# A change to a kernel

A Trainium2 kernel in raw Bass. Each change is traced through the code before it is run; then its result is given, and at the end why.

## The inputs

From the reference program:

~~~python
kernel_name = 'mk_xattn_ffn_d1_seqx_r2_a49de9'
~~~

The reference program's inputs, by name, type and shape:

~~~text
x: float32 [2, 2048, 512]
ctx_768: float32 [2, 77, 384]
L0_xattn_Wq: float32 [512, 512]
L0_xattn_Wk: float32 [384, 512]
L0_xattn_Wv: float32 [384, 512]
L0_xattn_Wo: float32 [512, 512]
L0_xattn_bo: float32 [512]
L0_ffn_gate_w: float32 [8, 512]
L0_ffn_w1: float32 [8, 512, 2048]
L0_ffn_w2: float32 [8, 2048, 512]
~~~

## The kernel

This version passes the check below. Parts that the changes do not touch are left out, as marked.

~~~python
import concourse.bass as bass
from concourse import mybir
from concourse.alu_op_type import AluOpType as ALU
from contextlib import ExitStack
F32 = mybir.dt.float32
F32R = mybir.dt.float32r
BF16 = mybir.dt.bfloat16
U32 = mybir.dt.uint32
ACT = mybir.ActivationFunctionType
AX = mybir.AxisListType
P = 128
B, S, D = 2, 2048, 512
H, HD = 8, 64
J, CK = 77, 384
E, F = 8, 2048
CAP = 2 * S // E
KD, KC, KF = D // P, CK // P, F // P
HJ = H * J
HALF = HJ // 2
MAIN, REST = 6 * J, 2 * J
PAIR = 2 * J
CH = [(c * P, min(P, HJ - c * P)) for c in range(-(-HJ // P))]
NCH = len(CH)
WC = NCH * P
TPB = 2
NT = S // P
NBLK = B * NT // TPB
COLS = B * E
CT = CAP // P
EPS = 1e-5
CAND = 3
ROUNDS = 15
NV = 5
def xattn_expert_choice(nc, x, ctx, wq, wk, wv, wo, bo, gate_w, w1, w2, out):
    xn2_rows = nc.dram_tensor("xn2_rows", (B * S, D), F32, kind="Internal").ap()
# ... lines 36 to 40 left out
    with top:
        def sb(scope, name, shape, dt=F32):
            return scope.enter_context(nc.sbuf_tensor(name, shape, dt))
        def sem(name):
            return top.enter_context(nc.semaphore(name))
# ... lines 46 to 60 left out
        XB = sb(top, "XB", [P, 2, TPB, D])
        XN = sb(top, "XN", [P, TPB, D])
# ... lines 63 to 71 left out
        ps = top.enter_context(nc.psum_tensor("ps", [P, 8, 512], F32))
# ... lines 73 to 99 left out
        G, GF = 4, KF // 4
# ... lines 101 to 105 left out
        AH = sb(attn, "AH", [P, B, KD, HJ], F32R)
        AL = sb(attn, "AL", [P, B, KD, HJ], F32R)
        BH = sb(attn, "BH", [P, B, NCH, D], F32R)
        BL = sb(attn, "BL", [P, B, NCH, D], F32R)
# ... lines 110 to 123 left out
        CONSTS = 9
# ... lines 125 to 136 left out
        def fold_bufs(n):
            kind, b, c = folds[n]
            pair = ps[:, 2 * (n % 4):2 * (n % 4) + 2, :]
            if kind == "A":
                src = pair[:, :, 0:HALF]
                hi, lo = (t[:, b, c, :].rearrange("p (h j) -> p h j", h=2) for t in (AH, AL))
            else:
                src = pair[:, 0, :]
                hi, lo = BH[:, b, c, :], BL[:, b, c, :]
            return src, hi, lo
        d_x = [sem(f"d_x{i}") for i in range(2)]
        d_xr = [sem(f"d_xr{i}") for i in range(2)]
        d_x1 = [sem(f"d_x1{i}") for i in range(2)]
        d_xn2 = [sem(f"d_xn2{i}") for i in range(2)]
        (v_st1, v_mv1, g_ve1, g_rs1, g_nb1, a_xn, p_xT, a_xTh, v_xTl, p_s, v_max, v_nmax, a_exp, v_rec, g_prob,
         p_pT, a_tails, v_tails, a_pTh, v_pTl, p_o, g_xr, v_x1, v_st2, v_mv2, g_ve2, g_rs2, g_nb2, a_xn2, p_xn2T,
         a_xn2T, p_g, v_gmax, v_gsub, a_gexp, v_gsum, v_grec, v_gate) = (sem(n) for n in (
             "v_st1 v_mv1 g_ve1 g_rs1 g_nb1 a_xn p_xT a_xTh v_xTl p_s v_max v_nmax a_exp v_rec g_prob "
             "p_pT a_tails v_tails a_pTh v_pTl p_o g_xr v_x1 v_st2 v_mv2 g_ve2 g_rs2 g_nb2 a_xn2 p_xn2T a_xn2T p_g "
             "v_gmax v_gsub a_gexp v_gsum v_grec v_gate").split())
        def sp_setup(sp):
            sp.dma_start(ctx_sb[:], ctx.rearrange("b j c -> j b c")).then_inc(d_ctx, 16)
# ... lines 159 to 191 left out
        def pe_setup(pe):
# ... lines 193 to 228 left out
            for n, (kind, b, c) in enumerate(folds):
# ... lines 230 to 236 left out
                else:
                    lo, hi = c * P, (c + 1) * P
                    ts = [t for t in range(KD) if t * PAIR < hi and (t + 1) * PAIR > lo]
                    for t in ts:
                        last = nc.tensor.matmul(ps[:, 2 * (n % 4), :], vx[:, b, t, lo:hi], wo_sb[:, t, :],
                                                start=(t == ts[0]), stop=(t == ts[-1]))
                last.then_inc(p_fold, 1)
        def act_setup(act):
            act_normalise(act, XB[:, 0], rs1, nb1, XN, g_nb1, a_xn, 0)
            act_xTh(act, 0)
            for n in range(len(folds)):
                act.wait_ge(p_fold, n + 1)
                src, hi, _ = fold_bufs(n)
                nc.scalar.activation(hi, src, ACT.Copy).then_inc(e_hi, 1)
        def dve_setup(dve):
# ... lines 252 to 262 left out
            for m, (dst, step, bank) in enumerate(((kx, 0, 2), (vx, PAIR, 4))):
# ... lines 264 to 266 left out
                for t in range(KD):
                    for h in range(2):
                        at = step * t + h * J
                        last = nc.vector.tensor_copy(
                            dst[h * HD:(h + 1) * HD, :, t, at:at + J],
                            ps[h * HD:(h + 1) * HD, bank + t // 2,
                               (t % 2) * B * J:(t % 2 + 1) * B * J].rearrange("p (b j) -> p b j", b=B))
# ... lines 274 to 286 left out
        XR = sb(tiles, "XR", [P, 2, TPB, D])
        PR = sb(tiles, "PR", [P, TPB, H, J])
        pTh = sb(tiles, "pTh", [P, TPB, NCH, P], F32R)
        pTl = sb(tiles, "pTl", [P, TPB, NCH, P], F32R)
        X1 = sb(tiles, "X1", [P, 2, TPB, D])
        XN2 = sb(tiles, "XN2", [P, 2, TPB, D])
        xn2T = sb(tiles, "xn2T", [P, TPB, D])
        st2 = sb(tiles, "st2", [P, TPB, 6])
        mv2 = sb(tiles, "mv2", [P, TPB, 2])
        rs2 = sb(tiles, "rs2", [P, TPB])
        ve2 = sb(tiles, "ve2", [P, TPB])
        nb2 = sb(tiles, "nb2", [P, TPB])
        nmax = sb(tiles, "nmax", [P, TPB, H])
        smax = sb(tiles, "smax", [P, TPB, H])
# ... lines 301 to 307 left out
        FIRST, LAST = -1, NBLK
        LOOP = (4, NBLK // B + 2)
        def steps(eng, body):
            for i in range(FIRST, LOOP[0]):
                body(i, i % 2, i // 2, lambda n: 0 <= n < NBLK)
            with eng.Fori(LOOP[0] // 2, LOOP[1] // 2, 1) as k:
                for u in range(2):
                    body(2 * k + u, u, k, lambda n: True)
            for i in range(LOOP[1], LAST + 1):
                body(i, i % 2, i // 2, lambda n: 0 <= n < NBLK)
        def transposed(i, has):
            return has(i + 1) and not at(i, -1)
        def tile_scores(t):
            return ps[:, 2 * t:2 * t + 2, 0:HALF].rearrange("p s (h j) -> p s h j", j=J)
        TAIL = CH[-1][1]
        tails = ps[0:TAIL, 1:3, HALF:HALF + P]
        gate_sc = ps[:, 3, HALF:HALF + TPB * E].rearrange("p (t e) -> p t e", e=E)
        gate_sc7 = ps[:, 7, 0:TPB * E].rearrange("p (t e) -> p t e", e=E)
        (s_init, s_bits, s_cand, s_hit, s_cnt, s_tot, s_kept, s_best, s_thr, s_link, s_mask, s_before, s_placed, s_vals, h_hot,
         h_used, h_found, h_fsum, h_idx) = (sem(n) for n in (
             "s_init s_bits s_cand s_hit s_cnt s_tot s_kept s_best s_thr s_link s_mask s_before s_placed s_vals h_hot "
             "h_used h_found h_fsum h_idx").split())
        SLOTS = 3
        GATED = NBLK // B + 2
        CHOICE = GATED + ROUNDS // SLOTS
        def at(i, n):
            return isinstance(i, int) and i == n
        def round_at(i, slot):
            if not isinstance(i, int):
                return None
            k = (i - GATED) * SLOTS + slot - (SLOTS - 1)
            return k if 0 <= k < ROUNDS else None
        def choice(bank):
            inside, sums = ps[:, bank, 128:128 + E * NT], ps[:, bank, 256:256 + E * NT]
            return inside, sums, ps[:, bank, 384:384 + E * CAND], ps[:, bank, 416:416 + NV * CT]
        BANK = (0, 7)
        def round_bank(b, k):
            return BANK[1] if b == 1 else 0 if k % SLOTS == 0 else 3
        chained = [0]
        def link(ins):
            chained[0] += 1
            ins.then_inc(s_link, 1)
            nc.vector.wait_ge(s_link, chained[0])
        def u32(t):
            return t[:].bitcast(U32)
        def spread(t):
            return t[:].unsqueeze(2).broadcast_to([P, E, NT])
        def each_cand(t):
            return t.unsqueeze(2).broadcast_to([P, E, CAND])
        def dve_narrow(dve, b, k):
            n = b * ROUNDS + k + 1
            counts = choice(round_bank(b, k))[2].rearrange("p (e m) -> p e m", m=CAND)
            dve.wait_ge(s_tot, n)
            nc.vector.scalar_tensor_tensor(out=kept[:], in0=counts, scalar=float(CAP), in1=cand[:],
                                           op0=ALU.is_ge, op1=ALU.mult).then_inc(s_kept, 1)
            dve.wait_ge(s_kept, n)
            nc.vector.tensor_reduce(best[:], kept[:], AX.X, ALU.max).then_inc(s_best, 1)
            dve.wait_ge(s_best, n)
            nc.vector.tensor_tensor(thr[:], thr[:], best[:], ALU.max).then_inc(s_thr, 1)
        def dve_round(dve, b, k):
            n = b * ROUNDS + k + 1
            if k == 0:
                dve.wait_ge(v_gate, (b + 1) * (NBLK // B))
                if b == 0:
                    nc.vector.memset(chain[:], 1.0)
                    link(nc.vector.memset(hit[:, 0, 0, 0:1], 0.0))
                    nc.vector.memset(chain[:, :, 0:1], 0.0)
                for m in range(CAND):
                    nc.vector.memset(bits[:, :, m:m + 1], 2.0 ** (32 * m - 95))
                nc.vector.memset(thr[:], 0.0).then_inc(s_init, 1)
                dve.wait_ge(s_init, b + 1)
            else:
                dve_narrow(dve, b, k - 1)
                dve.wait_ge(s_thr, n - 1)
                dve.wait_ge(s_bits, n - 1)
            nc.vector.tensor_tensor(u32(cand), each_cand(u32(thr)), u32(bits), ALU.bitwise_or).then_inc(s_cand, 1)
            dve.wait_ge(s_cand, n)
            shape = [P, E, CAND, NT]
            nc.vector.tensor_tensor(hit[:], probs[:, b].unsqueeze(2).broadcast_to(shape),
                                    cand[:].unsqueeze(3).broadcast_to(shape), ALU.is_ge).then_inc(s_hit, 1)
            nc.vector.tensor_scalar(u32(bits), u32(bits), 2, None, ALU.logical_shift_right).then_inc(s_bits, 1)
            dve.wait_ge(s_hit, n)
            with nc.allow_low_precision(reason="counts up to 16 are exact in bfloat16"):
                nc.vector.tensor_reduce(cnt[:], hit[:].rearrange("p e m t -> p (e m) t"), AX.X,
                                        ALU.add).then_inc(s_cnt, 1)
        def pe_round(pe, b, k):
            pe.wait_ge(s_cnt, b * ROUNDS + k + 1)
            nc.tensor.matmul(choice(round_bank(b, k))[2], ones_bf[:], cnt[:], start=True, stop=True).then_inc(s_tot, 1)
        def dve_masks(dve, b):
            dve_narrow(dve, b, ROUNDS - 1)
            dve.wait_ge(s_thr, (b + 1) * ROUNDS)
            nc.vector.tensor_tensor(tied[:], probs[:, b], spread(thr), ALU.is_equal)
            link(nc.vector.tensor_tensor(above[:], probs[:, b], spread(thr), ALU.is_gt))
            with nc.allow_low_precision(reason="counts up to 16 are exact in bfloat16"):
                nc.vector.tensor_reduce(cnt[:, 0:E], above[:], AX.X, ALU.add).then_inc(s_mask, 1)
        def pe_before(pe, b, m):
            pe.wait_ge(s_mask, 2 * b + m + 1)
            inside, sums, counts, _ = choice(BANK[b])
            if m == 0:
                nc.tensor.matmul(counts[:, 0:E], ones_bf[:], cnt[:, 0:E], start=True, stop=True)
            flat = (tied, chosen)[m][:].rearrange("p c t -> p (c t)")
            nc.tensor.matmul(inside, before_bf[:], flat, start=True, stop=True)
            nc.tensor.matmul(sums, ones_bf[:], flat, start=True, stop=True).then_inc(s_before, 1)
        def dve_places(dve, b, m):
            dve.wait_ge(s_before, 2 * b + m + 1)
            inside, sums, _, _ = choice(BANK[b])
            link(nc.vector.tensor_tensor_scan(run[:].rearrange("p c t -> p (c t)"),
                                              chain[:].rearrange("p c t -> p (c t)"), sums, 0.0, ALU.mult, ALU.add))
            link(nc.vector.tensor_tensor(run2[:], run[:], sums.rearrange("p (c t) -> p c t", t=NT), ALU.subtract))
            nc.vector.tensor_tensor(place[:], run2[:], inside.rearrange("p (c t) -> p c t", t=NT),
                                    ALU.add).then_inc(s_placed, 1)
            dve.wait_ge(s_placed, 2 * b + m + 1)
        def dve_chosen(dve, b):
            dve.wait_ge(s_before, 2 * b + 1)
            nc.vector.tensor_scalar(room[:], choice(BANK[b])[2][:, 0:E], -1.0, float(CAP), ALU.mult, ALU.add)
            dve_places(dve, b, 0)
            link(nc.vector.tensor_tensor(q1[:], place[:], spread(room), ALU.is_lt))
            link(nc.vector.tensor_tensor(q2[:], q1[:], tied[:], ALU.mult))
            nc.vector.tensor_tensor(chosen[:], q2[:], above[:], ALU.add).then_inc(s_mask, 1)
        def dve_gate_parts(b):
            prob = probs[:, b]
            link(nc.vector.tensor_copy(gp[0][:], prob))
            link(nc.vector.tensor_tensor(rest1[:], prob, gp[0][:], ALU.subtract))
            link(nc.vector.tensor_copy(gp[1][:], rest1[:]))
            link(nc.vector.tensor_tensor(rest2[:], rest1[:], gp[1][:], ALU.subtract))
            link(nc.vector.tensor_copy(gp[2][:], rest2[:]))
        def dve_rows(dve, b):
            link(nc.vector.tensor_scalar(q1[:], place[:], float(P), None, ALU.is_ge))
            link(nc.vector.scalar_tensor_tensor(out=q2[:], in0=place[:], scalar=float(2 * P), in1=q1[:],
                                                op0=ALU.is_ge, op1=ALU.add))
            link(nc.vector.scalar_tensor_tensor(out=quarter[:], in0=place[:], scalar=float(3 * P), in1=q2[:],
                                                op0=ALU.is_ge, op1=ALU.add))
            link(nc.vector.scalar_tensor_tensor(out=q1[:], in0=quarter[:], scalar=float(-P), in1=place[:],
                                                op0=ALU.mult, op1=ALU.add))
            link(nc.vector.scalar_tensor_tensor(out=q2[:], in0=q1[:], scalar=1.0, in1=chosen[:],
                                                op0=ALU.add, op1=ALU.mult))
            link(nc.vector.tensor_scalar(row[:, b], q2[:], -1.0, None, ALU.add))
        def dve_vals(b, e0, e1):
            n0, n1 = e0 * NT, e1 * NT
            shape = [P, n1 - n0, CT]
            def each(t):
                return t.unsqueeze(2).broadcast_to(shape)
            quarters = inq[:].rearrange("p c t q -> p (c t) q")[:, n0:n1, :]
            link(nc.vector.tensor_tensor(quarters, each(quarter[:].rearrange("p c t -> p (c t)")[:, n0:n1]),
                                         quarter_iota[:].unsqueeze(1).broadcast_to(shape), ALU.is_equal))
            numbers = [part_iota[:].broadcast_to([P, n1 - n0]), tile_iota[:, b].rearrange("p e t -> p (e t)")[:, n0:n1],
                       *(g[:].rearrange("p c t -> p (c t)")[:, n0:n1] for g in gp)]
            for v, number in enumerate(numbers):
                last = nc.vector.tensor_tensor(vals[:, b, e0:e1, :, v, :].rearrange("p c t q -> p (c t) q"),
                                               quarters, each(number), ALU.mult)
            last.then_inc(s_vals, 1)
# ... lines 459 to 462 left out
        def dve_one_hot(c):
            shape = [P, NT, P]
            nc.vector.tensor_tensor(hot[:], rows_flat[:, bass.ds(c * NT, NT)].unsqueeze(2).broadcast_to(shape),
                                    col_iota[:].unsqueeze(1).broadcast_to(shape), ALU.is_equal).then_inc(h_hot, 1)
        def pe_lookup(pe, c, bank):
            pe.wait_ge(h_hot, c + 1)
            for t in range(NT):
                last = nc.tensor.matmul(choice(bank)[3], hot[:, t, :],
                                        vals_flat[:, bass.ds(c * (NT * NV * CT) + t * NV * CT, NV * CT)],
                                        start=(t == 0), stop=(t == NT - 1))
            last.then_inc(h_used, 1)
        def dve_found(dve, c, bank):
            dve.wait_ge(h_used, c + 1)
            nc.vector.tensor_copy(found[:].rearrange("p v q -> p (v q)"), choice(bank)[3]).then_inc(h_found, 1)
            dve.wait_ge(h_found, c + 1)
            nc.vector.tensor_tensor(fsum[:], found[:, 2, :], found[:, 3, :], ALU.add).then_inc(h_fsum, 1)
            nc.vector.scalar_tensor_tensor(out=flat_idx[:, bass.ds(c * CT, CT)], in0=found[:, 1, :], scalar=float(P),
                                           in1=found[:, 0, :], op0=ALU.mult, op1=ALU.add)
            dve.wait_ge(h_fsum, c + 1)
            nc.vector.tensor_tensor(flat_gate[:, bass.ds(c * CT, CT)], fsum[:], found[:, 4, :],
                                    ALU.add).then_inc(h_idx, 1)
# ... lines 484 to 494 left out
        def passed(eng, sem, value):
            eng.wait_ge(sem, value)
            eng.sem_inc(f_passed, 1)
        def sp_weights(sp, i, e, g, wait):
            a, b = w1_g[e, :, :, g * GF * P:(g + 1) * GF * P], w2_g[e, :, g * GF:(g + 1) * GF, :]
            if wait:
                passed(sp, f_w2l, i * KF + (g - 1) * GF)
            sp.dma_start(w1_raw[:, g % 2], a).then_inc(f_raw[g % 2], 16)
            sp.dma_start(w2_raw[:, g % 2], b).then_inc(f_raw[g % 2], 16)
        def sp_attention(sp):
            def step(i, u, half, has):
# ... lines 506 to 512 left out
                for kind, n in lanes:
# ... lines 514 to 525 left out
                    else:
                        to1, to2, done = out_blk[n], xn2_blk[n], sp.snap(n + 1)
                        sp.wait_ge(v_x1, done)
                        sp.dma_start(to1, X1[:, u]).then_inc(d_x1[u], 16)
                        sp.wait_ge(a_xn2, done)
                        sp.dma_start(to2, XN2[:, u]).then_inc(d_xn2[u], 16)
            def has_(has, n):
                return has(n) if isinstance(n, int) else True
            def early(i, n, k):
                return n >= k if isinstance(n, int) else True
# ... lines 536 to 548 left out
        def pool_rstd(pool, mv, ve, rs, nb, ready, mid, scaled, done, used, n):
            pool.wait_ge(ready, n + 1)
            if not isinstance(n, int) or n > 0:
                pool.wait_ge(used, n)
            pool.tensor_tensor(nb[:], mv[:, :, 0], minus_c[:], ALU.mult)
            pool.tensor_tensor(ve[:], mv[:, :, 1], eps_c[:], ALU.add).then_inc(mid, 1)
            pool.wait_ge(mid, n + 1)
            pool.tensor_tensor(rs[:], ve[:], pow_c[:], ALU.pow).then_inc(scaled, 1)
            pool.wait_ge(scaled, n + 1)
            pool.tensor_tensor(nb[:], nb[:], rs[:], ALU.mult).then_inc(done, 1)
        def pool_gather(pool, i, first):
            if not first:
                passed(pool, f_rows, i * CT * 16)
            pool.wait_ge(h_idx, i + 1)
            pool.tensor_copy(gidx[:], flat_idx[:, bass.ds(i * CT, CT)]).then_inc(f_gidx, 1)
            passed(pool, f_gidx, i + 1)
            if first:
                pool.wait_ge(a_xn, NBLK)
                for u in range(2):
                    pool.wait_ge(d_xn2[u], 16 * NBLK // B // 2)
            else:
                passed(pool, f_tr, i * KD)
# ... lines 571 to 575 left out
        def pool_attention(pool):
            def step(i, u, half, has):
                if has(i - 1):
                    if at(i, 1):
                        pool.wait_ge(d_bo, 16 * TPB)
                    pool.wait_ge(d_xr[1 - u], 16 * half + 16 * u)
                    pool.tensor_tensor(XR[:, 1 - u], XR[:, 1 - u], bo_rows[:], ALU.add).then_inc(g_xr, 1)
                if at(i, NBLK):
                    pool_gather(pool, 0, True)
                if has(i - 2):
                    pool_rstd(pool, mv2, ve2, rs2, nb2, v_mv2, g_ve2, g_rs2, g_nb2, a_xn2, i - 2)
                if has(i + 2):
                    pool_rstd(pool, mv1, ve1, rs1, nb1, v_mv1, g_ve1, g_rs1, g_nb1, a_xn, i + 2)
# ... lines 589 to 594 left out
        def act_gate_exp(act, n):
            act.wait_ge(v_gsub, n + 1)
            nc.scalar.activation(gexp[:], gsub[:], ACT.Exp).then_inc(a_gexp, 1)
        def act_xn2T(act, n):
            act.wait_ge(p_xn2T, n + 1)
            nc.scalar.activation(xn2T[:], ps[:, 6:8, :], ACT.Copy).then_inc(a_xn2T, 1)
        def act_normalise(act, src, rs, nb, dst, ready, done, n):
            act.wait_ge(ready, n + 1)
            for t in range(TPB):
                last = nc.scalar.activation(dst[:, t, :], src[:, t, :], ACT.Identity, bias=nb[:, t:t + 1],
                                            scale=rs[:, t:t + 1])
            last.then_inc(done, 1)
        def act_xTh(act, n):
            act.wait_ge(p_xT, n + 1)
            nc.scalar.activation(xTh[:], ps[:, 6:8, :], ACT.Copy).then_inc(a_xTh, 1)
        def act_attention(act):
            def exp(i, t):
                act.wait_ge(v_nmax, 2 * i + t + 1)
                for h in range(H):
                    last = nc.scalar.activation(PR[:, t, h, :], tile_scores(t)[:, h // 4, h % 4, :], ACT.Exp,
                                                bias=nmax[:, t, h:h + 1], scale=HD ** -0.5,
                                                accum_out=ssum[:, t * H + h:t * H + h + 1])
                last.then_inc(a_exp, 1)
            def step(i, u, half, has):
                if has(i - 1):
                    act.wait_ge(p_pT, i)
                    nc.scalar.activation(pTh[0:TAIL, :, NCH - 1, :], tails, ACT.Copy).then_inc(a_tails, 1)
                    nc.scalar.activation(pTh[:, :, 0:NCH - 1, :],
                                         ps[:, 6:8, :].rearrange("p t (c q) -> p t c q", q=P),
                                         ACT.Copy).then_inc(a_pTh, 1)
                if has(i - 3):
                    act_gate_exp(act, i - 3)
                if has(i):
                    exp(i, 0)
                if transposed(i, has):
                    act_xTh(act, i + 1)
                if has(i - 2):
                    if not isinstance(i, int) or i >= 4:
                        act.wait_ge(d_xn2[u], 16 * half - 16)
                    act_normalise(act, X1[:, u], rs2, nb2, XN2[:, u], g_nb2, a_xn2, i - 2)
                if has(i):
                    exp(i, 1)
                if has(i + 2):
                    act_normalise(act, XB[:, u], rs1, nb1, XN, g_nb1, a_xn, i + 2)
                if has(i - 2):
                    act_xn2T(act, i - 2)
            steps(act, step)
        def stats(src, st, done):
            for t in range(TPB):
                last = nc.vector.bn_stats(st[:, t, :], src[:, t, :])
            last.then_inc(done, 1)
        def aggregate(st, mv, done):
            for t in range(TPB):
                last = nc.vector.bn_aggr(mv[:, t, :], st[:, t, :])
            last.then_inc(done, 1)
        def dve_gate_scores(dve, n, scores):
            dve.wait_ge(p_g, n + 1)
            nc.vector.tensor_reduce(gmax[:], scores, AX.X, ALU.max).then_inc(v_gmax, 1)
            dve.wait_ge(v_gmax, n + 1)
            nc.vector.tensor_tensor(gsub[:], scores, gmax[:].unsqueeze(2).broadcast_to([P, TPB, E]),
                                    ALU.subtract).then_inc(v_gsub, 1)
        def dve_gate(dve, n):
            dve.wait_ge(a_gexp, n + 1)
            nc.vector.tensor_reduce(gsum[:], gexp[:], AX.X, ALU.add).then_inc(v_gsum, 1)
            dve.wait_ge(v_gsum, n + 1)
            nc.vector.reciprocal(grec[:], gsum[:]).then_inc(v_grec, 1)
            dve.wait_ge(v_grec, n + 1)
            b, pair = n // (NBLK // B), n % (NBLK // B) if isinstance(n, int) else n & (NBLK // B - 1)
            flat = probs[:].rearrange("p b e t -> p (b e t)")
            for t in range(TPB):
                to = b * (E * NT) + pair * TPB + t
                last = nc.vector.tensor_scalar(flat[:, bass.ds(to, E, step=NT)], gexp[:, t, :],
                                               grec[:, t:t + 1], None, ALU.mult)
            last.then_inc(v_gate, 1)
        def dve_x1(dve, n, u, stored):
            dve.wait_ge(p_o, n + 1)
            dve.wait_ge(g_xr, n + 1)
            if stored is not None:
                dve.wait_ge(d_x1[u], stored)
            nc.vector.tensor_tensor(X1[:, u], ps[:, 4:6, :], XR[:, u], ALU.add).then_inc(v_x1, 1)
        def dve_xTl(dve, n):
            dve.wait_ge(a_xTh, n + 1)
            nc.vector.tensor_tensor(xTl[:], ps[:, 6:8, :], xTh[:].bitcast(F32), ALU.subtract).then_inc(v_xTl, 1)
        def dve_attention(dve):
            def maximum(i, t):
                dve.wait_ge(p_s, 2 * i + t + 1)
                nc.vector.tensor_reduce(smax[:, t, :].rearrange("p (s h) -> p s h", s=2), tile_scores(t),
                                        AX.X, ALU.max).then_inc(v_max, 1)
                dve.wait_ge(v_max, 2 * i + t + 1)
                nc.vector.tensor_scalar(nmax[:, t, :], smax[:, t, :], -HD ** -0.5, None,
                                        ALU.mult).then_inc(v_nmax, 1)
            def step(i, u, half, has):
                if round_at(i, 0) is not None:
                    dve_round(dve, 0, round_at(i, 0))
                if at(i, CHOICE + 1):
                    dve_places(dve, 0, 1)
                    dve_rows(dve, 0)
                if has(i - 1):
# ... lines 693 to 697 left out
                    nc.vector.tensor_tensor(pTl[:, :, 0:NCH - 1, :],
                                            ps[:, 6:8, :].rearrange("p t (c q) -> p t c q", q=P),
                                            pTh[:, :, 0:NCH - 1, :].bitcast(F32), ALU.subtract).then_inc(v_pTl, 1)
                if round_at(i, 1) is not None:
                    dve_round(dve, 0, round_at(i, 1))
                if has(i - 3) and not at(i, CHOICE + 1):
                    dve_gate_scores(dve, i - 3, gate_sc)
                if has(i - 2):
                    dve_x1(dve, i - 2, u, 16 * half - 16 if not isinstance(i, int) or i >= 4 else None)
                if at(i, CHOICE + 1):
                    dve_vals(0, 0, 1)
                    dve_one_hot(0)
                    dve_found(dve, 0, BANK[0])
                    dve_gate_scores(dve, i - 3, gate_sc)
                if has(i):
                    maximum(i, 0)
                if has(i - 2):
                    dve.wait_ge(v_x1, i - 1)
                    stats(X1[:, u], st2, v_st2)
                if has(i + 2):
                    dve.wait_ge(d_x[u], 16 * half + 32)
# ... lines 719 to 727 left out
                if has(i + 2):
                    dve.wait_ge(v_st1, i + 3)
                if at(i, CHOICE):
                    dve.wait_ge(p_s, 2 * i + 2)
                    dve_masks(dve, 0)
# ... lines 733 to 736 left out
                if has(i - 3):
                    dve_gate(dve, i - 3)
                if transposed(i, has):
                    dve_xTl(dve, i + 1)
                if has(i):
                    for t in range(TPB):
                        dve.wait_ge(a_exp, 2 * i + t + 1)
                        nc.vector.reciprocal(srec[:, t * H:(t + 1) * H],
                                             ssum[:, t * H:(t + 1) * H]).then_inc(v_rec, 1)
                if round_at(i, 2) is not None:
                    dve_round(dve, 0, round_at(i, 2))
                if at(i, GATED + 1):
                    dve_gate_parts(0)
                if at(i, CHOICE):
                    dve_chosen(dve, 0)
            steps(dve, step)
            dve_x1(dve, NBLK - 1, (NBLK - 1) % 2, 16 * (NBLK // 2 - 1))
            dve.wait_ge(v_x1, NBLK)
            stats(X1[:, (NBLK - 1) % 2], st2, v_st2)
            dve.wait_ge(g_nb2, NBLK - 1)
            dve.wait_ge(v_st2, NBLK)
            aggregate(st2, mv2, v_mv2)
        def pe_xT():
            for t in range(TPB):
                for dk in range(KD):
                    last = nc.tensor.transpose(ps[:, 6 + t, dk * P:(dk + 1) * P],
                                               XN[:, t, dk * P:(dk + 1) * P], ident[:])
            last.then_inc(p_xT, 1)
        def pe_gate(scores):
            for t in range(TPB):
                for dk in range(KD):
                    last = nc.tensor.matmul(scores[:, t, :], xn2T[:, t, dk * P:(dk + 1) * P], gwT[:, dk, :],
                                            start=(dk == 0), stop=(dk == KD - 1))
            last.then_inc(p_g, 1)
        def pe_xn2T(u):
            for t in range(TPB):
                for dk in range(KD):
                    last = nc.tensor.transpose(ps[:, 6 + t, dk * P:(dk + 1) * P],
                                               XN2[:, u, t, dk * P:(dk + 1) * P], ident[:])
            last.then_inc(p_xn2T, 1)
        def pe_attention(pe):
            def three(psum, pairs, **kw):
                n = len(pairs)
                for k, (wh, wl, mh, ml) in enumerate(pairs):
                    nc.tensor.matmul(psum, wh, mh, start=(k == 0), stop=False, **kw)
                    nc.tensor.matmul(psum, wh, ml, start=False, stop=False, **kw)
                    last = nc.tensor.matmul(psum, wl, mh, start=False, stop=(k == n - 1), **kw)
                return last
            def second_norm(i, u, has):
                pe.wait_ge(a_xn2, i - 1)
                if has(i + 1):
                    pe.wait_ge(v_xTl, i + 2)
                pe_xn2T(u)
            def step(i, u, half, has):
                if round_at(i - 1, 2) is not None:
                    pe_round(pe, 0, round_at(i - 1, 2))
                if at(i, CHOICE + 1):
                    pe_before(pe, 0, 1)
                if has(i - 1):
                    pe.wait_ge(g_prob, 2 * i - 1)
                    if has(i - 3):
                        pe.wait_ge(a_xn2T, i - 2)
                    elif has(i):
                        pe.wait_ge(v_xTl, i + 1)
# ... lines 801 to 808 left out
                if has(i - 3):
                    pe.wait_ge(a_xn2T, i - 2)
                    pe_gate(gate_sc)
                if round_at(i, 0) is not None:
                    pe_round(pe, 0, round_at(i, 0))
                if at(i, 0):
                    pe.wait_ge(e_lo, len(folds))
                if has(i):
# ... lines 817 to 824 left out
                    for t in range(TPB):
                        for part in range(2):
                            if has(i - 1) and (t, part) == (0, 1):
                                pe.wait_ge(v_tails, i)
                            if has(i - 3) and (t, part) == (1, 1):
                                pe.wait_ge(v_gsub, i - 2)
                            if round_at(i, 1) is not None and (t, part) == (1, 1):
                                pe_round(pe, 0, round_at(i, 1))
                            last = three(ps[:, 2 * t + part, 0:HALF],
# ... lines 834 to 837 left out
                        last.then_inc(p_s, 1)
                if transposed(i, has):
                    pe.wait_ge(a_xn, i + 2)
                    if has(i - 1):
                        pe.wait_ge(v_pTl, i)
                    pe_xT()
                if has(i - 1):
                    pe.wait_ge(v_pTl, i)
                    if has(i - 2):
                        pe.wait_ge(v_x1, i - 1)
                    n = i - 1
                    if isinstance(n, int):
                        batch = n // (NBLK // B)
                        base = [(batch * NCH + c) * D for c in range(NCH)]
                    else:
                        base0 = pe.snap(n // (NBLK // B) * (NCH * D))
                        base = [base0 + c * D for c in range(NCH)]
                    fh, fl = (m[:].rearrange("p b k n -> p (b k n)") for m in (BH, BL))
                    for t in range(TPB):
                        last = three(ps[:, 4 + t, :],
                                     [(pTh[0:k, t, c, :], pTl[0:k, t, c, :],
                                       fh[0:k, bass.ds(base[c], D)], fl[0:k, bass.ds(base[c], D)])
                                      for c, (_, k) in enumerate(CH)])
                        if t == 0 and has(i - 2) and not at(i, NBLK):
                            second_norm(i, u, has)
                        if t == 0 and at(i, CHOICE):
                            pe.wait_ge(a_exp, 2 * i + 1)
                            pe_before(pe, 0, 0)
                        if t == 0 and at(i, CHOICE + 1):
                            pe.wait_ge(s_vals, 1)
                            pe_lookup(pe, 0, BANK[0])
                    last.then_inc(p_o, 1)
                elif has(i - 2):
                    second_norm(i, u, has)
                if at(i, CHOICE + 1):
                    second_norm(i, u, has)
            steps(pe, step)
        tiles.close()
        attn.close()
        ffn = ExitStack()
        SLOTS1, SLOTS2 = 4, 8
        w1h = sb(ffn, "w1h", [P, SLOTS1, KD, P], F32R)
        w1l = sb(ffn, "w1l", [P, SLOTS1, KD, P], F32R)
        w2h = sb(ffn, "w2h", [P, SLOTS2, D], F32R)
        w2l = sb(ffn, "w2l", [P, SLOTS2, D], F32R)
        eTh = sb(ffn, "eTh", [P, 2, KD, CAP], F32R)
        eTl = sb(ffn, "eTl", [P, 2, KD, CAP], F32R)
        hf = sb(ffn, "hf", [P, 2, CAP])
        hh = sb(ffn, "hh", [P, 4, CAP], F32R)
        hl = sb(ffn, "hl", [P, 4, CAP], F32R)
        Y = sb(ffn, "Y", [P, CT, D])
        flat_eTh = eTh[:].rearrange("p b k n -> p (b k n)")
        flat_eTl = eTl[:].rearrange("p b k n -> p (b k n)")
        EB = KD * CAP
        def columns(eng, body):
            body(0, True)
            body(1, True)
            with eng.Fori(2, COLS - 1, 1) as i:
                body(i, True)
            body(COLS - 1, False)
        ROUNDS_AT = range(2, 2 + ROUNDS)
        CHOICE_AT = ROUNDS_AT[-1] + 1
        LOOKUP = 3
        TURNS = tuple(range(KF // 2, KF, 2))
        def sp_experts(sp):
            for g in range(2, G):
                sp_weights(sp, 0, 0, g, True)
            with sp.Fori(1, COLS, 1) as i:
                for g in range(G):
                    sp_weights(sp, i, i & (E - 1), g, True)
        def pool_experts(pool):
            def body(i, more):
                if more:
                    pool_gather(pool, i + 1, False)
                pool.tensor_copy(sidx[:], flat_idx[:, bass.ds(i * CT, CT)]).then_inc(f_sidx, 1)
                passed(pool, f_sidx, i + 1)
                for c in range(CT):
                    if c < CT // 2:
                        passed(pool, f_yd, i * (CT // 2) + c + 1)
                    else:
                        passed(pool, f_ya, i * (CT // 2) + c - CT // 2 + 1)
                    pool.indirect_dma_start(out=out_rows,
                                            out_offset=bass.IndirectOffsetOnAxis(ap=sidx[:, c:c + 1], axis=0),
                                            in_=Y[:, c, :], in_offset=None, compute_op=ALU.add,
                                            ).then_inc(f_scat, 16)
                passed(pool, f_scat, (i + 1) * CT * 16)
                pool.sem_inc(f_yfree, 1)
            pool_rstd(pool, mv2, ve2, rs2, nb2, v_mv2, g_ve2, g_rs2, g_nb2, a_xn2, NBLK - 1)
            for u in range(2):
                pool.wait_ge(d_xn2[u], 16 * NBLK // 2)
                pool.wait_ge(d_x1[u], 16 * NBLK // 2)
            columns(pool, body)
        def act_experts(act):
            def weights(i, f, wait1, wait2):
                g, j = divmod(f, GF)
                if j == 0:
                    act.wait_ge(f_raw[g % 2], 64 * i + 32 * (g // 2 + 1))
                if wait1 is not None:
                    act.wait_ge(f_up, wait1)
                nc.scalar.activation(w1h[:, f % SLOTS1], w1_raw[:, g % 2, :, j * P:(j + 1) * P],
                                     ACT.Copy).then_inc(f_w1h, 1)
                if wait2 is not None:
                    act.wait_ge(f_down, wait2)
                nc.scalar.activation(w2h[:, f % SLOTS2], w2_raw[:, g % 2, j, :], ACT.Copy).then_inc(f_w2h, 1)
            def token_chunk(i, k, bank):
                act.wait_ge(f_tr, i * KD + k + 1)
                half = (i & 1) * EB
                nc.scalar.activation(flat_eTh[:, bass.ds(half + k * CAP, CAP)], ps[:, bank, :],
                                     ACT.Copy).then_inc(f_eTh, 1)
            def body(i, more):
                for f in range(KF):
                    if f + 2 < KF:
                        weights(i, f + 2, i * KF + f - 1 if f >= 2 else None,
                                i * KF + f - 5 if f >= 6 else None)
                    elif more:
                        weights(i + 1, f + 2 - KF, i * KF + f - 1, i * KF + f - 5)
                    act.wait_ge(f_up, i * KF + f + 1)
                    if f >= 2:
                        act.wait_ge(f_h, i * KF + f - 1)
                    nc.scalar.activation(hf[:, f % 2, :], ps[:, 4 + f % 2, :], ACT.Gelu).then_inc(f_gelu, 1)
                    if at(i, 0) and f == 0:
                        act_gate_exp(act, NBLK - 2)
                        act_xn2T(act, NBLK - 1)
                    if at(i, 0) and f == 2:
                        act_gate_exp(act, NBLK - 1)
                    if more and f - 1 in TURNS:
                        token_chunk(i + 1, TURNS.index(f - 1), 6)
                act.wait_ge(f_yfree, i + 1)
                for c in range(CT // 2, CT):
                    if c < CT - 1:
                        act.wait_ge(f_out, i * (CT - 1) + c + 1)
                    else:
                        act.wait_ge(f_down, (i + 1) * KF)
                    nc.scalar.activation(Y[:, c, :], ps[:, c, :], ACT.Copy,
                                         scale=flat_gate[:, bass.ds(i * CT + c, 1)]).then_inc(f_ya, 1)
            act.wait_ge(p_o, NBLK)
            for f in range(2):
                weights(0, f, None, None)
            for k in range(KD):
                token_chunk(0, k, k)
            u = (NBLK - 1) % 2
            act.wait_ge(d_xn2[u], 16 * (NBLK // 2 - 1))
            act_normalise(act, X1[:, u], rs2, nb2, XN2[:, u], g_nb2, a_xn2, NBLK - 1)
            columns(act, body)
        def dve_experts(dve):
            def weights(f, n):
                g, j = divmod(f, GF)
                dve.wait_ge(f_w1h, n + 1)
                nc.vector.tensor_tensor(w1l[:, f % SLOTS1], w1_raw[:, g % 2, :, j * P:(j + 1) * P],
                                        w1h[:, f % SLOTS1].bitcast(F32), ALU.subtract).then_inc(f_w1l, 1)
                dve.wait_ge(f_w2h, n + 1)
                nc.vector.tensor_tensor(w2l[:, f % SLOTS2], w2_raw[:, g % 2, j, :],
                                        w2h[:, f % SLOTS2].bitcast(F32), ALU.subtract).then_inc(f_w2l, 1)
            def token_chunk(i, k, bank):
                dve.wait_ge(f_eTh, i * KD + k + 1)
                at = bass.ds((i & 1) * EB + k * CAP, CAP)
                nc.vector.tensor_tensor(flat_eTl[:, at], ps[:, bank, :], flat_eTh[:, at].bitcast(F32),
                                        ALU.subtract).then_inc(f_eTl, 1)
            def body(i, more):
                for f in range(KF):
                    if f + 2 < KF or more:
                        weights((f + 2) % KF, i * KF + f + 2)
                    dve.wait_ge(f_gelu, i * KF + f + 1)
                    if f >= 4:
                        dve.wait_ge(f_down, i * KF + f - 3)
                    nc.vector.tensor_copy(hh[:, f % 4], hf[:, f % 2, :]).then_inc(f_hh, 1)
                    dve.wait_ge(f_hh, i * KF + f + 1)
                    nc.vector.tensor_tensor(hl[:, f % 4], hf[:, f % 2, :], hh[:, f % 4].bitcast(F32),
                                            ALU.subtract).then_inc(f_h, 1)
                    if more and f == LOOKUP - 2:
                        dve_one_hot(i + 1)
                    if more and f == LOOKUP:
                        dve_found(dve, i + 1, BANK[1])
                    if at(i, 0) and f == 0:
                        dve_gate(dve, NBLK - 2)
                        dve_vals(0, 1, E)
                    if at(i, 0) and f == 1:
                        dve_gate_scores(dve, NBLK - 1, gate_sc7)
                    if at(i, 0) and f == 2:
                        dve_gate(dve, NBLK - 1)
                    q = i * KF + f if isinstance(i, int) else None
                    if q in ROUNDS_AT:
                        dve_round(dve, 1, q - ROUNDS_AT[0])
                    if q == CHOICE_AT:
                        dve_masks(dve, 1)
                    if q == CHOICE_AT + 2:
                        dve_chosen(dve, 1)
                    if q == CHOICE_AT + 4:
                        dve_places(dve, 1, 1)
                        dve_rows(dve, 1)
                    if q == CHOICE_AT + 5:
                        dve_gate_parts(1)
                    if q == CHOICE_AT + 6:
                        dve_vals(1, 0, E)
                    if more and f - 1 in TURNS:
                        token_chunk(i + 1, TURNS.index(f - 1), 6)
                dve.wait_ge(f_yfree, i + 1)
                for c in range(CT // 2):
                    dve.wait_ge(f_out, i * (CT - 1) + c + 1)
                    nc.vector.tensor_scalar(Y[:, c, :], ps[:, c, :], flat_gate[:, bass.ds(i * CT + c, 1)],
                                            None, ALU.mult).then_inc(f_yd, 1)
            dve.sem_inc(f_yfree, 1)
            for f in range(2):
                weights(f, f)
            for k in range(KD):
                token_chunk(0, k, k)
            dve_gate_scores(dve, NBLK - 2, gate_sc7)
            columns(dve, body)
        def pe_experts(pe):
            def transposes(i, k, bank):
                if k == 0:
                    pe.wait_ge(f_rows, 16 * CT * (i + 1))
                if bank == 6:
                    pe.wait_ge(f_eTl, i * KD + k)
                for c in range(CT):
                    last = nc.tensor.transpose(ps[:, bank, c * P:(c + 1) * P],
                                               rows_in[:, c, k * P:(k + 1) * P], ident[:])
                last.then_inc(f_tr, 1)
            def up(i, f):
                pe.wait_ge(f_w1l, i * KF + f + 1)
                if f == 0:
                    pe.wait_ge(f_eTl, (i + 1) * KD)
                if at(i, 0) and f == 0:
                    pe.wait_ge(v_x1, NBLK)
                if f >= 2:
                    pe.wait_ge(f_gelu, i * KF + f - 1)
                for k in range(KD):
                    chunk = bass.ds(halves[0] + k * CAP, CAP)
                    wh, wl = w1h[:, f % SLOTS1, k, :], w1l[:, f % SLOTS1, k, :]
                    nc.tensor.matmul(ps[:, 4 + f % 2, :], wh, flat_eTh[:, chunk], start=(k == 0), stop=False)
                    nc.tensor.matmul(ps[:, 4 + f % 2, :], wh, flat_eTl[:, chunk], start=False, stop=False)
                    last = nc.tensor.matmul(ps[:, 4 + f % 2, :], wl, flat_eTh[:, chunk], start=False,
                                            stop=(k == KD - 1))
                last.then_inc(f_up, 1)
            def down(i, f):
                pe.wait_ge(f_h, i * KF + f + 1)
                pe.wait_ge(f_w2l, i * KF + f + 1)
                for c in range(CT):
                    th, tl = (t[:, f % 4, c * P:(c + 1) * P] for t in (hh, hl))
                    wh, wl = w2h[:, f % SLOTS2, :], w2l[:, f % SLOTS2, :]
                    nc.tensor.matmul(ps[:, c, :], th, wh, start=(f == 0), stop=False)
                    nc.tensor.matmul(ps[:, c, :], th, wl, start=False, stop=False)
                    last = nc.tensor.matmul(ps[:, c, :], tl, wh, start=False, stop=(f == KF - 1))
                    if f == KF - 1 and c < CT - 1:
                        last.then_inc(f_out, 1)
                last.then_inc(f_down, 1)
            halves = [0]
            def body(i, more):
                halves[0] = (i & 1) * EB if isinstance(i, int) else pe.snap((i & 1) * EB)
                for f in range(KF):
                    up(i, f)
                    q = i * KF + f if isinstance(i, int) else None
                    if at(i, 0) and f == 0:
                        pe.wait_ge(a_xn2, NBLK)
                        pe.wait_ge(v_gsub, NBLK - 1)
                        pe_xn2T((NBLK - 1) % 2)
                    if at(i, 0) and f == 1:
                        pe.wait_ge(a_xn2T, NBLK)
                        pe_gate(gate_sc7)
                    if q is not None and q - 1 in ROUNDS_AT:
                        pe_round(pe, 1, q - 1 - ROUNDS_AT[0])
                    if more and f == LOOKUP:
                        pe_lookup(pe, i + 1, BANK[1])
                    if q == CHOICE_AT + 1:
                        pe_before(pe, 1, 0)
                    if q == CHOICE_AT + 3:
                        pe_before(pe, 1, 1)
                    if f >= 2:
                        down(i, f - 2)
                    if more and f in TURNS:
                        transposes(i + 1, TURNS.index(f), 6)
                for f in range(KF - 2, KF):
                    down(i, f)
            pe.wait_ge(v_gsub, NBLK - 2)
            for k in range(KD):
                transposes(0, k, k)
            pe.wait_ge(a_xn2T, NBLK - 1)
            pe_gate(gate_sc7)
            columns(pe, body)
        with nc.Block() as block:
            @block.sync
            def _(sp):
                sp_setup(sp)
                sp_attention(sp)
                sp_experts(sp)
            @block.gpsimd
            def _(pool):
                pool_setup(pool)
                pool_attention(pool)
                pool_experts(pool)
            @block.scalar
            def _(act):
                act_setup(act)
                act_attention(act)
                act_experts(act)
            @block.vector
            def _(dve):
                dve_setup(dve)
                dve_attention(dve)
                dve_experts(dve)
            @block.tensor
            def _(pe):
                pe_setup(pe)
                pe_attention(pe)
                pe_experts(pe)
        ffn.close()
_INS = ['x', 'ctx_768', 'L0_xattn_Wq', 'L0_xattn_Wk', 'L0_xattn_Wv', 'L0_xattn_Wo', 'L0_xattn_bo', 'L0_ffn_gate_w',
        'L0_ffn_w1', 'L0_ffn_w2']
def kernel(**inputs):
    import numpy as _np
    import concourse.bacc as _bacc
    from concourse import mybir as _mybir
# ... lines 1150 to 1152 left out
    for name in _INS:
        a = _np.ascontiguousarray(inputs[name])
        arrays[f"in_{name}_dram"] = a
        args.append(nc.dram_tensor(f"in_{name}_dram", a.shape, _mybir.dt.from_np(a.dtype), kind="ExternalInput").ap())
    out = nc.dram_tensor("out_dram", (B, S, D), _mybir.dt.float32, kind="ExternalOutput").ap()
# ... lines 1158 to 1161 left out
~~~

## The check

Each version is built for the chip and then run in the instruction-level simulator with its race detector on. The run must end, and the outputs must be finite and agree with the reference within bounds. A version can fail by a data race, a semaphore race, a deadlock, NaN or inf, wrong values, a read of memory that it has not written, or a refusal by the build. The simulator fills memory that was never written with NaN and refuses most reads of bytes that still belong to an earlier tile. The race detector takes semaphore waits and drains, with what follows from them, as order. Queue order serves between TensorE's matmuls and transposes, except in the row-tile case below; on another engine it does not order a compute instruction's write after an earlier compute instruction's read, whatever the distance. It also counts as data races, when nothing orders them, two engines on one PSUM bank and 32-partition quadrant, reads included; two matmuls from different row tiles of one tiling mode into one bank and quadrant; and two Pool instructions in which different Q7 cores both read or both write the same 16 partitions, the cores being counted from each operand's start partition. A wait on an engine's compute instruction covers its earlier compute instructions. Most reads of SBUF or PSUM bytes last written under another tensor's name are refused, padding included.

## Change 1, to the kernel above

~~~diff
--- before.py
+++ after.py
@@ -636,7 +636,7 @@
                     exp(i, 1)
                 if has(i + 2):
                     act_normalise(act, XB[:, u], rs1, nb1, XN, g_nb1, a_xn, i + 2)
-                if has(i - 2):
+                if has(i - 2) and not at(i, NBLK):
                     act_xn2T(act, i - 2)
             steps(act, step)
         def stats(src, st, done):
@@ -869,8 +869,6 @@
                     last.then_inc(p_o, 1)
                 elif has(i - 2):
                     second_norm(i, u, has)
-                if at(i, CHOICE + 1):
-                    second_norm(i, u, has)
             steps(pe, step)
         tiles.close()
         attn.close()
@@ -895,7 +893,7 @@
             with eng.Fori(2, COLS - 1, 1) as i:
                 body(i, True)
             body(COLS - 1, False)
-        ROUNDS_AT = range(2, 2 + ROUNDS)
+        ROUNDS_AT = range(3, 3 + ROUNDS)
         CHOICE_AT = ROUNDS_AT[-1] + 1
         LOOKUP = 3
         TURNS = tuple(range(KF // 2, KF, 2))
@@ -956,9 +954,13 @@
                         act.wait_ge(f_h, i * KF + f - 1)
                     nc.scalar.activation(hf[:, f % 2, :], ps[:, 4 + f % 2, :], ACT.Gelu).then_inc(f_gelu, 1)
                     if at(i, 0) and f == 0:
+                        u = (NBLK - 1) % 2
+                        act.wait_ge(d_xn2[u], 16 * (NBLK // 2 - 1))
+                        act_normalise(act, X1[:, u], rs2, nb2, XN2[:, u], g_nb2, a_xn2, NBLK - 1)
+                    if at(i, 0) and f == 1:
                         act_gate_exp(act, NBLK - 2)
                         act_xn2T(act, NBLK - 1)
-                    if at(i, 0) and f == 2:
+                    if at(i, 0) and f == 3:
                         act_gate_exp(act, NBLK - 1)
                     if more and f - 1 in TURNS:
                         token_chunk(i + 1, TURNS.index(f - 1), 6)
@@ -975,9 +977,7 @@
                 weights(0, f, None, None)
             for k in range(KD):
                 token_chunk(0, k, k)
-            u = (NBLK - 1) % 2
-            act.wait_ge(d_xn2[u], 16 * (NBLK // 2 - 1))
-            act_normalise(act, X1[:, u], rs2, nb2, XN2[:, u], g_nb2, a_xn2, NBLK - 1)
+            act_xn2T(act, NBLK - 2)
             columns(act, body)
         def dve_experts(dve):
             def weights(f, n):
@@ -1009,25 +1009,27 @@
                     if more and f == LOOKUP:
                         dve_found(dve, i + 1, BANK[1])
                     if at(i, 0) and f == 0:
-                        dve_gate(dve, NBLK - 2)
+                        dve_gate_scores(dve, NBLK - 2, gate_sc7)
                         dve_vals(0, 1, E)
                     if at(i, 0) and f == 1:
+                        dve_gate(dve, NBLK - 2)
+                    if at(i, 0) and f == 2:
                         dve_gate_scores(dve, NBLK - 1, gate_sc7)
-                    if at(i, 0) and f == 2:
+                    if at(i, 0) and f == 3:
                         dve_gate(dve, NBLK - 1)
                     q = i * KF + f if isinstance(i, int) else None
                     if q in ROUNDS_AT:
                         dve_round(dve, 1, q - ROUNDS_AT[0])
                     if q == CHOICE_AT:
                         dve_masks(dve, 1)
-                    if q == CHOICE_AT + 2:
+                    if q == CHOICE_AT + 3:
                         dve_chosen(dve, 1)
-                    if q == CHOICE_AT + 4:
+                    if q == CHOICE_AT + 5:
                         dve_places(dve, 1, 1)
                         dve_rows(dve, 1)
-                    if q == CHOICE_AT + 5:
+                    if q == CHOICE_AT + 7:
                         dve_gate_parts(1)
-                    if q == CHOICE_AT + 6:
+                    if q == CHOICE_AT + 8:
                         dve_vals(1, 0, E)
                     if more and f - 1 in TURNS:
                         token_chunk(i + 1, TURNS.index(f - 1), 6)
@@ -1041,7 +1043,6 @@
                 weights(f, f)
             for k in range(KD):
                 token_chunk(0, k, k)
-            dve_gate_scores(dve, NBLK - 2, gate_sc7)
             columns(dve, body)
         def pe_experts(pe):
             def transposes(i, k, bank):
@@ -1087,20 +1088,24 @@
                 for f in range(KF):
                     up(i, f)
                     q = i * KF + f if isinstance(i, int) else None
-                    if at(i, 0) and f == 0:
+                    if at(i, 0) and f in (0, 2):
+                        pe.wait_ge(a_xn2T, NBLK - 1 + f // 2)
+                        pe_gate(gate_sc7)
+                    if at(i, 0) and f == 1:
                         pe.wait_ge(a_xn2, NBLK)
                         pe.wait_ge(v_gsub, NBLK - 1)
                         pe_xn2T((NBLK - 1) % 2)
-                    if at(i, 0) and f == 1:
-                        pe.wait_ge(a_xn2T, NBLK)
-                        pe_gate(gate_sc7)
                     if q is not None and q - 1 in ROUNDS_AT:
                         pe_round(pe, 1, q - 1 - ROUNDS_AT[0])
+                    if at(i, 0) and f == LOOKUP:
+                        pe.wait_ge(v_gsub, NBLK)
+                    if at(i, 1) and f == LOOKUP:
+                        pe.wait_ge(s_mask, 3)
                     if more and f == LOOKUP:
                         pe_lookup(pe, i + 1, BANK[1])
-                    if q == CHOICE_AT + 1:
+                    if q == CHOICE_AT + 2:
                         pe_before(pe, 1, 0)
-                    if q == CHOICE_AT + 3:
+                    if q == CHOICE_AT + 4:
                         pe_before(pe, 1, 1)
                     if f >= 2:
                         down(i, f - 2)
@@ -1111,8 +1116,8 @@
             pe.wait_ge(v_gsub, NBLK - 2)
             for k in range(KD):
                 transposes(0, k, k)
-            pe.wait_ge(a_xn2T, NBLK - 1)
-            pe_gate(gate_sc7)
+            pe.wait_ge(a_xn2, NBLK - 1)
+            pe_xn2T((NBLK - 2) % 2)
             columns(pe, body)
         with nc.Block() as block:
             @block.sync
~~~

### Trace

1. Hunks in order.
   - `act_attention`: `act_xn2T(act, i - 2)` is skipped at i = NBLK (xn2T, banks 6 and 7, `a_xn2T`).
   - `pe_attention`: `second_norm` at CHOICE + 1 is removed (XN2, banks 6 and 7, `p_xn2T`).
   - `ROUNDS_AT` becomes `range(3, 3 + ROUNDS)`; `CHOICE_AT` follows.
   - `act_experts` body: the normalise of block 15 is put at f = 0, `act_gate_exp(14)` and `act_xn2T(15)` at f = 1, `act_gate_exp(15)` at f = 3.
   - `act_experts` prologue: the normalise is replaced by `act_xn2T(act, NBLK - 2)`.
   - `dve_experts`: gate scores of 14 at f = 0, gate of 14 at f = 1, scores of 15 at f = 2, gate of 15 at f = 3; chosen +3, places +5, parts +7, vals +8; the prologue scores are removed.
   - `pe_experts`: gates at f = 0 and 2, transpose of 15 at f = 1, new waits on `v_gsub` and `s_mask` at LOOKUP, `pe_before` at +2 and +4; the prologue now has `pe_xn2T` of block 14.

2. Constants: NBLK = 16, NT = 16, KF = 16, CT = 4, COLS = 16. GATED = 10 and CHOICE = 15, so CHOICE + 1 = 16 = NBLK. `ROUNDS_AT` is 3..17 and `CHOICE_AT` is 18. Columns 0 and 1 run with integer i, so q = 16·i + f exists through 31. All the moved q positions, 18 to 26, lie in column 1. No choice step is lost.

3. Does block 14 keep one transpose? At i = 16 the inner call is skipped by `not at(i, NBLK)`, so the removed call was the only one there. The new `pe.wait_ge(a_xn2, NBLK - 1)` waits for 15, which ACT reaches in step 16. `pe_xn2T(0)` raises `p_xn2T` from 14 to 15. Banks 6 and 7 last held the pT of block 15; PE waited `v_pTl` at 16 in step 16 before its output matmuls. ACT's `act_xn2T(14)` waits `p_xn2T >= 15`, which also comes after PE's `pe_gate` of block 13, the last reader of xn2T. These counts agree.

4. Block 14's gate. PE f = 0 waits `a_xn2T >= 15` and writes bank 7 columns 0:16, `p_g` = 15. DVE f = 0 runs `dve_gate_scores(14)`, giving `v_gsub` = 15; its write to gsub follows the wait `a_gexp >= 14` made in step 16. ACT f = 1 waits `v_gsub >= 15`. That increment follows `dve_gate(13)` on DVE, and a wait covers earlier instructions, so gexp is free.

5. Block 15. ACT f = 0 waits `d_xn2[1] >= 112` (seven stores, the last for block 13) and `g_nb2 >= 16`, then raises `a_xn2` to 16. PE f = 1 waits `a_xn2 >= 16` and `v_gsub >= 15`, so bank 7 is no longer being read by DVE when the transposes write it. ACT f = 1 copies it out, `a_xn2T` = 16. PE f = 2 waits `NBLK - 1 + 1` = 16 and gates, `p_g` = 16. DVE f = 2 takes the scores, `v_gsub` = 16; ACT f = 3 takes the exp; DVE f = 3 takes the gate, `v_gate` = 16, directly before `dve_round(1, 0)`, which waits for 16.

6. Could those waits form a cycle? ACT f = 1 needs PE f = 1, which needs ACT f = 0 and DVE f = 0. DVE f = 0 needs PE f = 0, which needs only the ACT prologue. PE f = 2 needs ACT f = 1; DVE f = 1 needs `a_gexp` = 15 from ACT f = 1. PE f = 3 needs `v_gsub >= 16` from DVE f = 2, which needs PE f = 2. Every edge points backwards, so there is no deadlock. Pool waits `d_xn2[1] >= 128` before its columns; this store now follows ACT f = 0, and Pool's rows are first needed at PE f = 8, so that closes too.

7. Does the later read of X1 meet Y, since ffn reuses freed space? Y is first written after `f_out`, which follows `down(0, 15)`, which needs `f_h` = 16 and so ACT's gelu of f = 15. That gelu's increment covers the f = 0 normalise. The read is safely earlier, whatever the exact offsets.

8. Bank 7 in column 0. PE f = 3 waits `v_gsub >= 16`, so `pe_lookup(1, 7)` follows both DVE score reads. DVE f = 3 runs `dve_found(1, 7)` and then `dve_round(1, 0)`, whose `s_cnt` = 16 lets `pe_round(1, 0)` write at q = 4. That `s_cnt` comes later than found on DVE, so the found read is covered. Rounds 1 to 14 follow the same pattern, each narrow preceding the next count.

9. Bank 7 in column 1. DVE q = 17: `dve_round(1, 14)`. PE q = 18 (f = 2): `pe_round(1, 14)`. DVE q = 18: `dve_masks(dve, 1)`, whose narrow reads bank 7 and which then raises `s_mask` to 3. PE q = 19 (f = 3): `pe.wait_ge(s_mask, 3)`, then `pe_lookup(2, 7)` writes columns 416:436. DVE q = 19: `dve_found(2, 7)` waits `h_used >= 3` and reads columns 416:436 of bank 7.

10. PE q = 20 (f = 4): `pe_before(pe, 1, 0)` waits `2 * b + m + 1` = 3 on `s_mask`, a value already reached at DVE q = 18, before the found of q = 19. It then writes counts (384:392), inside (128:256) and sums (256:384), all in bank 7 and all quadrants. What orders these writes after the found read?

11. PE's waits between lookup and before are these. `down(1, 1)` waits `f_h >= 18` and `f_w2l >= 18`, from DVE f = 1 or earlier. `up(1, 4)` waits `f_w1l >= 21`, raised by the `weights` call at the start of DVE body f = 2, and `f_gelu >= 19`, ACT's f = 2, where ACT itself asked only `f_h >= 17`. None comes from an instruction after `dve_found` at f = 3. Its own increments `h_found`, `h_fsum` and `h_idx` are not waited on by PE; `h_idx` reaches PE only through Pool's gather and `f_rows`, at f = 8.

12. So a TensorE write and a VectorE read of bank 7, same quadrants, have no order between them. The Trainium skill's page "PSUM — Partial Sum Buffer" says that two different engines on one bank and quadrant collide even at disjoint columns, and that guarding must be by bank and quadrant. The distance of two dozen matmuls is timing, not an order. Before the change, before(1, 0) stood at q = 18, ahead of the lookup, and before(1, 1) at q = 20 waited `s_mask` 4, raised by chosen after found in body f = 3. The shift by two moved the wait value 3 past the lookup.

13. The rest: `pe_before(1, 1)` at q = 22 waits for 4, raised by `dve_chosen` at q = 21, after found. Places at q = 23 wait `s_before >= 4`. vals at q = 26 precede column 8's lookup. These close. The left-out lines of the attention parts do not touch column 1, so they cannot supply the missing edge.

14. Weighing: the gate and block 14/15 moves trace clean, with no deadlock and no stale value. The one fault is `pe_before(1, 0)` against `dve_found(2)` in bank 7, unordered by semaphores whatever the timing. The forecast is a data race reported as a PSUM bank conflict in column 1.

Verdict before the run: it fails with a data race (chance of passing: 5 in 100).

### Result

The version failed with a data race.

~~~text
PsumBankConflict: PSUM bank conflict (core 0): PE WRITE(ps) and the earlier DVE READ(ps) both use PSUM bank 7, partitions 0-31, and nothing orders them: the earlier instruction is DVE instruction #791 and engine PE is only synchronized with DVE instructions through #786.
Prior Instruction I-3265 : DVE TensorCopy wait:S[h_used]>=3 out=[dt.float32@found_set:[[20, 128], [1, 20]]] in=[dt.float32@ps_set+4000:[[4096, 128], [1, 20]]]  update:S[h_found]++1
Current Instruction I-6387 :  PE Matmult wait:S[s_mask]>=3 out=[dt.float32@ps_set+3968:[[4096, 128], [1, 8]]] in=[dt.bfloat16@cnt_set:[[24, 128], [1, 8]], dt.bfloat16@ones_bf_set:[[128, 128], [1, 128]]] start_tensor_calc=True stop_tensor_calc=True tile_size=(128, 128) tile_position=(0, 0) 
~~~

## Trying a fix

Steps 10 to 12 found this fault. I-3265 is the copy of `dve_found(2, 7)`, DVE #791; I-6387 is the counts matmul of `pe_before(1, 0)`, whose `s_mask` wait covers DVE only through #786. One repair is to make PE wait for that copy; its own `h_found`, 3 for column 2, is the direct signal.

~~~diff
--- before.py
+++ after.py
@@ -1105,4 +1105,5 @@
                         pe_lookup(pe, i + 1, BANK[1])
                     if q == CHOICE_AT + 2:
+                        pe.wait_ge(h_found, 3)
                         pe_before(pe, 1, 0)
                     if q == CHOICE_AT + 4:
~~~

`h_found` reaches 3 with the copies of columns 0, 1 and 2, so all three matmuls of `pe_before(1, 0)` follow the bank 7 read. The copy needs `h_used >= 3`, which PE raises one body step earlier, so no cycle forms. The fourth increment follows the third on DVE. `pe_before(1, 1)` still waits for `s_mask` 4. What remains is a later fault that the first one hid, perhaps in left-out lines; the printed later steps close. Chance of passing: 90 in 100.

The patched version passed the check.

The run confirms that one wait orders the bank 7 copy before the counts matmul, and that no later fault shows in this check; the patched version was not run on a chip. The patch cures the fault and keeps the whole change. It gives up an overlap: `down(1, 2)`, which follows in PE's queue, now also waits for the copy. The code shows another place: wait and `pe_before(pe, 1, 0)` after that `down`, untested.

## Why change 1 failed

The deciding rule is that two engines on one PSUM bank and quadrant must be ordered, even at disjoint columns. It comes from the check and from the Trainium skill's page "PSUM — Partial Sum Buffer". Before the change, `pe_before(pe, 1, 0)` stood ahead of the lookup in PE's queue. The page records wrong reads and `PSUM_COLLISION` on trn2, so on a chip the found read could come back wrong if the two accesses overlap in time; not run.

The trace in hindsight. The forecast was right, and steps 9 to 12 decided it. Step 7 tests X1 only against Y, while other `ffn` buffers such as `hf` and `hh` are written earlier; their offsets rest on left-out lines. The patched version keeps that placement, and its pass settles this for the simulator. Step 6 is incomplete where it says that PE's f = 0 needs only the ACT prologue: `up(0, 0)` also waits for `f_w1l` and `f_eTl` from DVE's prologue, which closes no cycle. The same pass shows no fault in the moved gate work of steps 3 to 6 and no deadlock in the simulator. The trace named no second fault, and none showed.

To carry over. When PE work is moved past another user of the same PSUM bank, recheck whether some chain of waits still orders it after the last access of another engine, read or write, to that bank and quadrant; a wait that was enough before the move can already be met.
